# A change to a kernel

A Trainium2 kernel in Tile for eight cores. Each change is traced through the code before it is run; then its result is given, and at the end why.

## The inputs

From the reference program:

~~~python
kernel_name = 'mk_adaln_d1_jaxref_r8_0be8da'
~~~

The reference program's inputs, by name, type and shape, before any split over the cores:

~~~text
L0_attn_x: bfloat16 [8, 512, 128]
L0_attn_pre_norm_w: bfloat16 [128]
L0_attn_conv_w: bfloat16 [128, 1, 4]
L0_attn_conv_b: bfloat16 [128]
L0_attn_w_a: bfloat16 [128, 128]
L0_attn_w_i: bfloat16 [128, 128]
L0_attn_w_v: bfloat16 [128, 128]
L0_attn_out_proj_w: bfloat16 [128, 128]
L0_attn_decay_bias: bfloat16 [128]
L0_attn_ffn_norm_w: bfloat16 [128]
L0_attn_w_gate_up: bfloat16 [1024, 128]
L0_attn_w_down: bfloat16 [128, 512]
L0_ffn_gamma: bfloat16 [128]
L0_ffn_beta: bfloat16 [128]
L0_ffn_Wr: bfloat16 [128, 8]
L0_ffn_br: bfloat16 [8]
L0_ffn_W1: bfloat16 [8, 128, 512]
L0_ffn_b1: bfloat16 [8, 512]
L0_ffn_W2: bfloat16 [8, 512, 128]
L0_ffn_b2: bfloat16 [8, 128]
L0_c: bfloat16 [8, 128]
L0_wmod: bfloat16 [128, 768]
~~~

## The kernel

This version passes the check below.

~~~python
from contextlib import ExitStack
from concourse import mybir
from concourse.masks import make_identity
F32 = mybir.dt.float32
BF = mybir.dt.bfloat16
ALU = mybir.AluOpType
ACT = mybir.ActivationFunctionType
AX = mybir.AxisListType
ET = mybir.EngineType
ALL = ("core_a", "core_b", "hbm")
LNEXP = "natural_log_exp_and_others"
def input_shard_spec():
    return {"L0_attn_x": (ALL, None, None), "L0_c": (ALL, None)}
def kernel(tc, ins, outs):
    nc = tc.nc
    pe, act, dve, pool, sp = nc.tensor, nc.scalar, nc.vector, nc.gpsimd, nc.sync
    out = outs[0]
    g = lambda k: ins[k][(slice(None),) * len(ins[k].shape)]
    with ExitStack() as es:
        sb = es.enter_context(tc.sbuf_pool(name="sb", bufs=1))
        ps = es.enter_context(tc.psum_pool(name="ps", bufs=1))
        def S(shape, dt, name):
            return sb.tile(shape, dt, name=name)
        def bank(tag, bufs, shape=(128, 512), dt=F32):
            return ps.tile(list(shape), dt, name=tag, tag=tag, bufs=bufs)
        W = lambda: bank("w", 4)
        TR = lambda: bank("tr", 1, (128, 512), BF)
        HV = lambda t_, h: t_[:, 256 * h:256 * h + 256]
        es.enter_context(tc.manual_schedule(engines={ET.PE, ET.Activation, ET.DVE, ET.Pool, ET.SP}))
        def load(t_, src):
            sp.dma_start(out=t_, in_=src)
        def col(k):
            t_ = S([128, 1], BF, "c_" + k)
            src = g(k)
            load(t_[:], src.rearrange("a d -> d a") if len(src.shape) == 2 else src.rearrange("(d a) -> d a", a=1))
            return t_
        x_sb = S([128, 2, 2, 128], BF, "x_sb")
        xv = g("L0_attn_x")[0].rearrange("(h p j) d -> p h j d", p=128, j=2)
        load(x_sb[:, 0], xv[:, 0])
        cT = col("L0_c")
        wmod = S([128, 768], BF, "wmod")
        load(wmod[:, 0:256], g("L0_wmod")[:, 0:256])
        load(x_sb[:, 1], xv[:, 1])
        wq = S([128, 3, 128], BF, "wq")
        for i, k in enumerate(["L0_attn_w_v", "L0_attn_w_a", "L0_attn_w_i"]):
            load(wq[:, i, :], g(k))
        cw = S([128, 4], BF, "cw")
        load(cw[:], g("L0_attn_conv_w").rearrange("d a k -> d (a k)"))
        pnw = col("L0_attn_pre_norm_w")
        load(wmod[:, 256:768], g("L0_wmod")[:, 256:768])
        cvb = col("L0_attn_conv_b")
        dcb = col("L0_attn_decay_bias")
        wo = S([128, 128], BF, "wo")
        load(wo[:], g("L0_attn_out_proj_w"))
        wgu = S([128, 2, 4, 128], BF, "wgu")
        load(wgu[:], g("L0_attn_w_gate_up").rearrange("(h p c) d -> p h c d", h=2, c=4))
        fnw = col("L0_attn_ffn_norm_w")
        wd = S([128, 128, 4], BF, "wd")
        load(wd[:], g("L0_attn_w_down").rearrange("d (p c) -> d p c", c=4))
        w1 = S([128, 8, 128, 4], BF, "w1")
        w2 = S([128, 8, 4, 128], BF, "w2")
        b1 = S([128, 8, 4], BF, "b1")
        load(w2[:, 0:4], g("L0_ffn_W2")[0:4].rearrange("e (p c) h -> p e c h", c=4))
        load(b1[:], g("L0_ffn_b1").rearrange("e (p c) -> p e c", c=4))
        load(w2[:, 4:8], g("L0_ffn_W2")[4:8].rearrange("e (p c) h -> p e c h", c=4))
        b2 = S([8, 128], BF, "b2")
        load(b2[:], g("L0_ffn_b2"))
        load(w1[:, 0:4], g("L0_ffn_W1")[0:4].rearrange("e d (p c) -> d e p c", c=4))
        gam = col("L0_ffn_gamma")
        bet = col("L0_ffn_beta")
        wr = S([128, 8], BF, "wr")
        load(wr[:], g("L0_ffn_Wr"))
        br = S([1, 8], BF, "br")
        load(br[:], g("L0_ffn_br").rearrange("(a e) -> a e", a=1))
        load(w1[:, 4:8], g("L0_ffn_W1")[4:8].rearrange("e d (p c) -> d e p c", c=4))
        act.preload_act_table_set(LNEXP)
        om = S([128, 128], BF, "om")
        dve.memset(om[:], 1.0 / 128)
        junk = S([128, 256], BF, "junk")
        dve.memset(junk[:], 0.0)
        ident = S([128, 128], BF, "ident")
        make_identity(nc, ident[:])
        identf = S([128, 128], F32, "identf")
        pool.tensor_copy(identf[:], ident[:])
        eln = S([128, 1], F32, "eln")
        dve.memset(eln[:], 1e-5)
        erm = S([128, 1], F32, "erm")
        dve.memset(erm[:], 1e-6)
        hnT = S([128, 515], BF, "hnT")
        dve.memset(hnT[:, 0:3], 0.0)
        ones1 = S([1, 128], BF, "ones1")
        dve.memset(ones1[:], 1.0)
        ones8 = S([8, 8], F32, "ones8")
        dve.memset(ones8[:], 1.0)
        onesc = S([128, 256], F32, "onesc")
        pool.memset(onesc[:], 1.0)
        RBf = S([128, 8 * 33], BF, "RBf")
        pool.memset(RBf[:], 0.0)
        RB = RBf[:, 0:256].rearrange("p (e c q) -> p e c q", e=8, c=4)
        def warm(n, cols=256):
            t_ = bank("jk", 1)
            for _ in range(n):
                pe.matmul(t_[:, 0:cols], om[:], junk[:, 0:cols], start=True, stop=True)
        warm(13)
        xs = lambda h, j: x_sb[:, h, j, :]
        mv = S([128, 2, 2, 2], F32, "mv")
        st = S([128, 2, 2, 6], F32, "st")
        lnv = S([128, 2, 2], F32, "lnv")
        rs = S([128, 2, 2], F32, "rs")
        z = S([128, 2, 2, 128], F32, "z")
        ce_ = S([128, 1], F32, "ce_")
        sc_ = S([128, 1], BF, "sc_")
        mod = S([128, 6], F32, "mod")
        sa, ca, ga, sb_, cb, gb = [mod[:, i:i + 1] for i in range(6)]
        def stats(h):
            for j in range(2):
                dve.bn_stats(st[:, h, j, :], xs(h, j))
            for j in range(2):
                dve.bn_aggr(mv[:, h, j, :], st[:, h, j, :])
        def rstd(h):
            act.activation(lnv[:, h], mv[:, h, :, 1], ACT.Ln, bias=eln[:])
            act.activation(rs[:, h], lnv[:, h], ACT.Exp, scale=-0.5)
        hT = S([128, 512], F32, "hT")
        hb = S([128, 512], BF, "hb")
        sq = S([128, 512], BF, "sq")
        lnr = S([128, 512], F32, "lnr")
        R = S([128, 512], F32, "R")
        tj = lambda ap: ap.rearrange("d (p j) -> d j p", j=2)
        zps = [None, None]
        def znorm(h):
            for j in range(2):
                dve.tensor_scalar(z[:, h, j], xs(h, j), mv[:, h, j, 0:1], rs[:, h, j:j + 1], op0=ALU.subtract, op1=ALU.mult)
        def ztr(h):
            zps[h] = W()
            for j in range(2):
                pe.transpose(zps[h][:, j * 128:(j + 1) * 128], z[:, h, j], identf[:])
        def hmod(h):
            dve.tensor_scalar(tj(HV(hT, h)), zps[h][:, 0:256].rearrange("d (j p) -> d j p", j=2), ca, sa, op0=ALU.mult, op1=ALU.add)
        def rms(h, src, dst, eps, lnt, Rt):
            mp_ = W()
            pe.matmul(mp_[:, 0:256], om[:], HV(dst, h), start=True, stop=True)
            act.activation(HV(lnt, h), mp_[:, 0:256], ACT.Ln, bias=eps[:])
            act.activation(HV(Rt, h), HV(lnt, h), ACT.Exp, scale=-0.5)
        stats(0)
        act.activation(ce_[:], cT[:], ACT.Exp, scale=-1.0)
        rstd(0)
        dve.tensor_scalar(ce_[:], ce_[:], 1.0, None, op0=ALU.add)
        dve.reciprocal(ce_[:], ce_[:])
        dve.tensor_tensor(sc_[:], ce_[:], cT[:], op=ALU.mult)
        mp = W()
        mpb = bank("xo", 2)
        def modcol(i, o):
            one = i in (1, 4)
            pe.matmul(o, wmod[:, 128 * i:128 * i + 128], sc_[:], start=True, stop=not one)
            if one:
                pe.matmul(o, ones1[:], ones1[:, 0:1], start=False, stop=True)
        for i in range(2):
            modcol(i, mp[:, i:i + 1])
        znorm(0)
        ztr(0)
        dve.tensor_copy(mod[:, 0:2], mp[:, 0:2])
        for j in range(2):
            dve.bn_stats(st[:, 1, j, :], xs(1, j))
        for j in range(2):
            dve.bn_aggr(mv[:, 1, j, :], st[:, 1, j, :])
        rstd(1)
        hmod(0)
        act.activation(HV(sq, 0), HV(hT, 0), ACT.Square)
        wqp = TR()
        for j in range(3):
            pe.transpose(wqp[:, j * 128:(j + 1) * 128], wq[:, j, :], ident[:])
        wqT = S([128, 3, 128], BF, "wqT")
        act.copy(wqT[:].rearrange("p a b -> p (a b)"), wqp[:, 0:384])
        warm(4)
        znorm(1)
        rms(0, None, sq, erm, lnr, R)
        warm(1)
        ztr(1)
        warm(1)
        for i in range(2, 6):
            modcol(i, mpb[:, i:i + 1])
        scw = S([128, 4], F32, "scw")
        dve.tensor_tensor(scw[:], cw[:], pnw[:].to_broadcast([128, 4]), op=ALU.mult)
        wk = S([128, 4, 3, 128], BF, "wk")
        def taps(k):
            dve.tensor_scalar(wk[:, k].rearrange("p a b -> p (a b)"), wqT[:].rearrange("p a b -> p (a b)"), scw[:, k:k + 1], None, op0=ALU.mult)
        taps(0)
        hmod(1)
        act.activation(HV(sq, 1), HV(hT, 1), ACT.Square)
        taps(1)
        dve.tensor_tensor(hnT[:, 3:259], HV(hT, 0), HV(R, 0), op=ALU.mult)
        taps(2)
        taps(3)
        dve.tensor_copy(mod[:, 2:6], mpb[:, 2:6])
        bias = S([128, 3], F32, "bias")
        warm(3)
        bp = W()
        for j in range(3):
            pe.matmul(bp[:, j:j + 1], wqT[:, j, :], cvb[:], start=True, stop=True)
        rms(1, None, sq, erm, lnr, R)
        sgn = S([128, 2], F32, "sgn")
        m2 = mod[:, 2:6:3]
        pool.tensor_scalar(sgn[:], m2, 0.0, 2.0, op0=ALU.is_ge, op1=ALU.mult)
        pool.tensor_scalar(sgn[:], sgn[:], -1.0, None, op0=ALU.add)
        pool.tensor_tensor(m2, m2, sgn[:], op=ALU.mult)
        pool.tensor_scalar(m2, m2, 0.25, None, op0=ALU.max)
        pool.tensor_tensor(m2, m2, sgn[:], op=ALU.mult)
        gbc = S([128, 128], BF, "gbc")
        pool.tensor_copy(gbc[:], gb.to_broadcast([128, 128]))
        sgc = S([128, 1], BF, "sgc")
        pool.tensor_tensor(sgc[:], gb, sb_, op=ALU.mult)
        gc = S([128, 1], F32, "gc")
        pool.tensor_tensor(gc[:], gb, cb, op=ALU.mult)
        sbc = S([128, 1], BF, "sbc")
        pool.tensor_copy(sbc[:], sb_)
        Cm = S([128, 128], BF, "Cm")
        pool.tensor_tensor(Cm[:], ident[:], om[:], op=ALU.subtract)
        dga = S([128, 128], BF, "dga")
        pool.tensor_scalar(dga[:], ident[:], ga, None, op0=ALU.mult)
        for h in range(2):
            pool.tensor_copy(HV(hb, h), HV(hT, h))
        dve.tensor_copy(bias[:], bp[:, 0:3])
        dve.tensor_tensor(bias[:, 1:2], bias[:, 1:2], dcb[:], op=ALU.add)
        a = S([128, 512], F32, "a")
        ig = S([128, 512], F32, "ig")
        vb = S([128, 512], F32, "vb")
        iv = S([128, 512], F32, "iv")
        a2 = S([128, 512], F32, "a2")
        def gate(h, j, q):
            for k in range(4):
                pe.matmul(q[:, 0:256], wk[:, k, j, :], hnT[:, k + 256 * h:k + 256 * h + 256], start=(k == 0), stop=(k == 3))
            return q
        qa0 = gate(0, 1, W())
        qi0 = gate(0, 2, W())
        qv0 = gate(0, 0, bank("tr", 1))
        dve.tensor_tensor(hnT[:, 259:515], HV(hT, 1), HV(R, 1), op=ALU.mult)
        dve.tensor_scalar(HV(vb, 0), qv0[:, 0:256], bias[:, 0:1], None, op0=ALU.add)
        qa1 = gate(1, 1, W())
        qi1 = gate(1, 2, W())
        qv1 = gate(1, 0, bank("tr", 1))
        gp = bank("xo", 2)
        pe.matmul(gp[:, 0:128], gbc[:], ident[:], start=True, stop=True)
        pe.matmul(gp[0:1, 128:256], sgc[:], ident[:], start=True, stop=True)
        pe.matmul(gp[:, 256:257], Cm[:], sbc[:], start=True, stop=True)
        wop = bank("xo", 2)
        pe.matmul(wop[:, 0:128], wo[:], ident[:], start=True, stop=True)
        pe.matmul(wop[:, 128:256], wo[:], dga[:], start=True, stop=True)
        gbb = S([128, 128], BF, "gbb")
        sgb = S([1, 128], BF, "sgb")
        csb = S([128, 1], F32, "csb")
        woT = S([128, 2, 128], BF, "woT")
        act.activation(HV(a, 0), qa0[:, 0:256], ACT.Sigmoid, bias=bias[:, 1:2])
        act.activation(HV(a, 1), qa1[:, 0:256], ACT.Sigmoid, bias=bias[:, 1:2])
        act.activation(HV(ig, 0), qi0[:, 0:256], ACT.Sigmoid, bias=bias[:, 2:3])
        act.activation(HV(ig, 1), qi1[:, 0:256], ACT.Sigmoid, bias=bias[:, 2:3])
        act.preload_act_table_set("sqrt_and_others")
        ac = S([128, 512], F32, "ac")
        cd = S([128, 512], F32, "cd")
        w = S([128, 512], F32, "w_")
        s_ = S([128, 512], F32, "s_")
        rec = S([128, 512], BF, "rec")
        def decay(h):
            dve.tensor_scalar(HV(ac, h), HV(a, h), 1e-10, None, op0=ALU.max)
            for n in range(4):
                c0 = 256 * h + 64 * n
                dve.tensor_tensor_scan(cd[:, c0:c0 + 64], ac[:, c0:c0 + 64], onesc[:, 0:64], 1e10, op0=ALU.mult, op1=ALU.mult)
        for h in range(2):
            pool.tensor_tensor(HV(a2, h), HV(a, h), HV(a, h), op=ALU.mult)
        dve.tensor_scalar(HV(vb, 1), qv1[:, 0:256], bias[:, 0:1], None, op0=ALU.add)
        decay(0)
        dve.tensor_copy(gbb[:], gp[:, 0:128])
        dve.tensor_copy(csb[:], gp[:, 256:257])
        decay(1)
        for h in range(2):
            pool.tensor_tensor(HV(iv, h), HV(vb, h), HV(ig, h), op=ALU.mult)
        wguT = S([128, 2, 4, 128], BF, "wguT")
        wdT = S([128, 4, 128], BF, "wdT")
        fnwf = S([128, 1], F32, "fnwf")
        gbe = S([128, 2], F32, "gbe")
        b1f = S([128, 8, 4], F32, "b1f")
        wgp = []
        for hf in range(2):
            p_ = ps.tile([128, 512], BF, name="xo", tag="xo", bufs=2)
            wgp.append(p_)
            for c in range(4):
                pe.transpose(p_[:, c * 128:(c + 1) * 128], wgu[:, hf, c, :], ident[:])
        wdp = bank("tr", 1)
        for c in range(4):
            pe.matmul(wdp[:, c * 128:(c + 1) * 128], wd[:, :, c], dga[:], start=True, stop=True)
        warm(12)
        for h in range(2):
            act.activation(HV(w, h), HV(a2, h), ACT.Sqrt, scale=-1.0, bias=1.0)
        act.preload_act_table_set(LNEXP)
        for h in range(2):
            dve.scalar_tensor_tensor(HV(cd, h), HV(cd, h), 1.0, HV(iv, h), op0=ALU.min, op1=ALU.mult)
            if h == 0:
                dve.tensor_copy(woT[:].rearrange("p a b -> p (a b)"), wop[:, 0:256])
                dve.tensor_copy(sgb[:], gp[0:1, 128:256])
            dve.scalar_tensor_tensor(HV(s_, h), HV(w, h), 1e-4, HV(cd, h), op0=ALU.max, op1=ALU.mult)
            if h == 0:
                dve.tensor_tensor_scan(HV(rec, 0), HV(ac, 0), HV(s_, 0), 0.0, op0=ALU.mult, op1=ALU.add)
        dve.tensor_tensor_scan(HV(rec, 1), HV(ac, 1), HV(s_, 1), rec[:, 255:256], op0=ALU.mult, op1=ALU.add)
        pool.tensor_copy(gbe[:, 0:1], gam[:])
        pool.tensor_copy(gbe[:, 1:2], bet[:])
        pool.tensor_copy(b1f[:], b1[:])
        pool.tensor_copy(fnwf[:], fnw[:])
        Mcb = S([128, 128], BF, "Mcb")
        pool.tensor_scalar(RBf[:].rearrange("p (e k) -> p e k", k=33)[:, :, 0:32:8], b1[:], 0.0, None, op0=ALU.max)
        w2g = S([128, 8, 4, 128], BF, "w2g")
        for e in range(8):
            pool.tensor_tensor(w2g[:, e], w2[:, e], gbb[:].unsqueeze(1).to_broadcast([128, 4, 128]), op=ALU.mult)
        sq2 = S([128, 512], BF, "sq2")
        lnr2 = S([128, 512], F32, "lnr2")
        R2 = S([128, 512], F32, "R2")
        hn2T = S([128, 512], BF, "hn2T")
        x1s, xos = [], []
        for h in range(2):
            x1 = W()
            x1s.append(x1)
            pe.matmul(x1[:, 0:256], ident[:], HV(hb, h), start=True, stop=False)
            pe.matmul(x1[:, 0:256], woT[:, 0], HV(rec, h), start=False, stop=True)
            act.activation(HV(sq2, h), x1[:, 0:256], ACT.Square)
            warm(3)
            dve.tensor_scalar(wguT[:, h].rearrange("p a b -> p (a b)"), wgp[h][:], fnwf[:], None, op0=ALU.mult)
            rms(h, None, sq2, erm, lnr2, R2)
            warm(3)
            dve.tensor_tensor(HV(hn2T, h), x1[:, 0:256], HV(R2, h), op=ALU.mult)
        dgc = S([128, 128], BF, "dgc")
        dve.tensor_scalar(dgc[:], ident[:], gc[:], None, op0=ALU.mult)
        dve.tensor_scalar(Mcb[:], Cm[:], cb, None, op0=ALU.mult)
        dve.tensor_copy(wdT[:].rearrange("p a b -> p (a b)"), wdp[:])
        for h in range(2):
            xo = bank("xo", 2)
            xos.append(xo)
            pe.matmul(xo[:, 0:256], dga[:], HV(hb, h), start=True, stop=False)
            for j in range(2):
                pe.matmul(tj(xo[:, 0:256])[:, j, :], xs(h, j), ident[:], start=False, stop=False)
            pe.matmul(xo[:, 0:256], woT[:, 1], HV(rec, h), start=False, stop=False)
        act.preload_act_table_set("silu_and_others")
        av = S([128, 4, 512], BF, "av")
        xob = S([128, 512], BF, "xob")
        cp = bank("tr", 1)
        ces = [(e, c) for e in range(8) for c in range(4)]
        def cemm(n):
            for _ in range(n):
                e, c = ces.pop(0)
                pe.matmul(cp[0:8, 0:128], RB[:, e, c, :], w2g[:, e, c, :], start=(e + c == 0), stop=(e == 7 and c == 3))
        sq3 = S([128, 512], BF, "sq3")
        lnr3 = S([128, 512], F32, "lnr3")
        R3 = S([128, 512], F32, "R3")
        zb = S([128, 512], BF, "zb")
        sq4 = S([128, 512], BF, "sq4")
        lnr4 = S([128, 512], F32, "lnr4")
        R4 = S([128, 512], F32, "R4")
        xh = S([128, 512], BF, "xh")
        xnT = S([128, 512], BF, "xnT")
        hc, hd, m3, m4 = [None, None], [None, None], [None, None], [None, None]
        def b2_hc(h):
            hc[h] = W()
            pe.matmul(hc[h][:, 0:256], Cm[:], HV(xob, h), start=True, stop=True)
        def b2_sq3(h):
            act.activation(HV(sq3, h), hc[h][:, 0:256], ACT.Square)
            m3[h] = W()
            pe.matmul(m3[h][:, 0:256], om[:], HV(sq3, h), start=True, stop=True)
        def b2_ln3(h):
            act.activation(HV(lnr3, h), m3[h][:, 0:256], ACT.Ln, bias=eln[:])
        def b2_exp3(h):
            act.activation(HV(R3, h), HV(lnr3, h), ACT.Exp, scale=-0.5)
            dve.tensor_tensor(HV(zb, h), hc[h][:, 0:256], HV(R3, h), op=ALU.mult)
            hd[h] = W()
            pe.matmul(hd[h][:, 0:256], Mcb[:], HV(zb, h), start=True, stop=True)
        def b2_sq4(h):
            act.activation(HV(sq4, h), hd[h][:, 0:256], ACT.Square, bias=csb[:])
            m4[h] = W()
            pe.matmul(m4[h][:, 0:256], om[:], HV(sq4, h), start=True, stop=True)
        def b2_ln4(h):
            act.activation(HV(lnr4, h), m4[h][:, 0:256], ACT.Ln, bias=eln[:])
        def b2_exp4(h):
            act.activation(HV(R4, h), HV(lnr4, h), ACT.Exp, scale=-0.5)
            dve.scalar_tensor_tensor(HV(xh, h), hd[h][:, 0:256], csb[:], HV(R4, h), op0=ALU.add, op1=ALU.mult)
            dve.tensor_scalar(HV(xnT, h), HV(xh, h), gbe[:, 0:1], gbe[:, 1:2], op0=ALU.mult, op1=ALU.add)
        for h in range(2):
            for c in range(4):
                gp = W()
                pe.matmul(gp[:, 0:256], wguT[:, 0, c, :], HV(hn2T, h), start=True, stop=True)
                pe.matmul(gp[:, 256:512], wguT[:, 1, c, :], HV(hn2T, h), start=True, stop=True)
                sl = sb.tile([128, 256], F32, name="sl", tag="sl", bufs=3)
                act.activation(sl[:], gp[:, 0:256], ACT.Silu)
                dve.tensor_tensor(HV(av[:, c], h), sl[:], gp[:, 256:512], op=ALU.mult)
                if h == 1 and c == 2:
                    for c_ in range(4):
                        pe.matmul(xos[0][:, 0:256], wdT[:, c_, :], HV(av[:, c_], 0), start=False, stop=(c_ == 3))
                if h == 1 and c == 2:
                    act.copy(HV(xob, 0), xos[0][:, 0:256])
                    b2_hc(0)
        b2_sq3(0)
        act.preload_act_table_set(LNEXP)
        for c in range(4):
            pe.matmul(xos[1][:, 0:256], wdT[:, c, :], HV(av[:, c], 1), start=False, stop=(c == 3))
        warm(2)
        tk = lambda ap, h, j: tj(HV(ap, h))[:, j, :]
        cemm(4)
        b2_ln3(0)
        act.copy(HV(xob, 1), xos[1][:, 0:256])
        b2_hc(1)
        cemm(4)
        b2_exp3(0)
        b2_sq3(1)
        cemm(6)
        b2_sq4(0)
        b2_ln3(1)
        cemm(4)
        b2_ln4(0)
        b2_exp3(1)
        cemm(14)
        b2_exp4(0)
        ce = S([8, 128], F32, "ce")
        cb2 = S([8, 128], F32, "cb2")
        dd = S([8, 128], BF, "dd")
        dve.tensor_copy(ce[:], cp[0:8, 0:128])
        dve.tensor_tensor(cb2[:], b2[:], gbb[0:8, :], op=ALU.mult)
        dve.tensor_tensor(cb2[:], ce[:], cb2[:], op=ALU.add)
        tp = bank("tr", 1)
        pe.matmul(tp[0:8, 0:128], ones8[:], cb2[:], start=True, stop=True)
        dve.tensor_tensor(dd[:], tp[0:8, 0:128], ce[:], op=ALU.subtract)
        lg = S([128, 4, 8], F32, "lg")
        t8 = S([128, 4, 8], F32, "t8")
        G = S([128, 4, 8], F32, "G")
        mk = S([128, 4, 8], F32, "mk")
        sm = S([128, 4], F32, "sm")
        GT = S([8, 512], BF, "GT")
        bc = lambda ap: ap.to_broadcast([128, 2, 8])
        def router_logits(h):
            lp = bank("tr", 1)
            for j in range(2):
                pe.matmul(lp[:, j * 8:j * 8 + 8], tk(xnT, h, j), wr[:], start=True, stop=False)
                pe.matmul(lp[:, j * 8:j * 8 + 8], ones1[:], br[:], start=False, stop=True)
            s2 = slice(2 * h, 2 * h + 2)
            dve.tensor_copy(lg[:, s2].rearrange("p a b -> p (a b)"), lp[:, 0:16])
            for j in range(2):
                dve.max(t8[:, 2 * h + j], lg[:, 2 * h + j])
            dve.tensor_tensor(mk[:, s2], lg[:, s2], bc(t8[:, s2, 1:2]), op=ALU.is_ge)
            dve.tensor_tensor(lg[:, s2], lg[:, s2], bc(t8[:, s2, 0:1]), op=ALU.subtract)
        def router_exp(h):
            s2 = slice(2 * h, 2 * h + 2)
            act.activation(G[:, s2], lg[:, s2], ACT.Exp)
        def router_gates(h):
            s2 = slice(2 * h, 2 * h + 2)
            dve.reduce_sum(sm[:, s2], G[:, s2], axis=AX.X)
            dve.reciprocal(sm[:, s2], sm[:, s2])
            dve.tensor_tensor(G[:, s2], G[:, s2], mk[:, s2], op=ALU.mult)
            dve.tensor_tensor(G[:, s2], G[:, s2], bc(sm[:, s2].unsqueeze(2)), op=ALU.mult)
        h1s = {}
        osb = S([128, 4, 128], BF, "osb")
        acc = S([128, 4, 128], F32, "acc")
        def cols(hs):
            return (0, 512) if len(hs) == 2 else (256 * hs[0], 256 * hs[0] + 256)
        def up_(e, hs, on_dve=(2,), before=None):
            lo, hi = cols(hs)
            h1 = sb.tile([128, 4, 512], BF, name="h1", tag="h1", bufs=4)
            for c in range(4):
                q = W()
                pe.matmul(q[:, 0:hi - lo], w1[:, e, :, c], xnT[:, lo:hi], start=True, stop=True)
                if before is not None and before(c) is not None:
                    before(c)(1)
                if c in on_dve:
                    dve.tensor_scalar(h1[:, c, lo:hi], q[:, 0:hi - lo], b1f[:, e, c:c + 1], 0.0, op0=ALU.add, op1=ALU.max)
                else:
                    act.activation(h1[:, c, lo:hi], q[:, 0:hi - lo], ACT.Relu, bias=b1f[:, e, c:c + 1])
            h1s[e, hs] = h1
        def down(e, hs):
            h1 = h1s.pop((e, hs))
            y = bank("xo", 2)
            for h in hs:
                for j in range(2):
                    t = 2 * h + j
                    for c in range(4):
                        pe.matmul(y[:, t * 128:(t + 1) * 128], tk(h1[:, c], h, j), w2g[:, e, c, :],
                                  start=(c == 0), stop=(c == 3))
            return y
        def gating(e, hs, y):
            for h in hs:
                for j in range(2):
                    t = 2 * h + j
                    dve.scalar_tensor_tensor((osb if e == 7 else acc)[:, t], y[:, t * 128:(t + 1) * 128], G[:, t, e:e + 1],
                                             acc[:, t], op0=ALU.mult, op1=ALU.add)
        def gtr(h):
            gtp = bank("tr", 1)
            for j in range(2):
                pe.transpose(gtp[0:8, j * 128:(j + 1) * 128], G[:, 2 * h + j, :], identf[:])
            act.copy(HV(GT, h), gtp[0:8, 0:256])
        def base(h):
            bs = bank("jk", 1)
            for j in range(2):
                t = 2 * h + j
                o = bs[:, j * 128:(j + 1) * 128]
                pe.matmul(o, tk(xob, h, j), ident[:], start=True, stop=False)
                pe.matmul(o, tk(zb, h, j), dgc[:], start=False, stop=False)
                pe.matmul(o, ones1[:], sgb[:], start=False, stop=False)
                pe.matmul(o, GT[:, t * 128:(t + 1) * 128], dd[:], start=False, stop=True)
            act.copy(acc[:, 2 * h:2 * h + 2].rearrange("p a b -> p (a b)"), bs[:, 0:256])
        H0, H1, HB = (0,), (1,), (0, 1)
        b2_sq4(1)
        router_logits(0)
        up_(0, H0, (), lambda c: (None, None, b2_ln4, b2_exp4)[c])
        router_exp(0)
        up_(1, H0, (2,))
        router_gates(0)
        gtr(0)
        router_logits(1)
        up_(0, H1, ())
        router_exp(1)
        base(0)
        router_gates(1)
        y = down(0, H0)
        gating(0, H0, y)
        up_(1, H1)
        y = down(1, H0)
        gating(1, H0, y)
        gtr(1)
        base(1)
        y = down(0, H1)
        gating(0, H1, y)
        units = [(1, H1), (2, HB), (3, HB), (4, HB), (5, HB), (6, H0), (7, H0), (6, H1), (7, H1)]
        every = S([128, 2, 8, 256], BF, "every")
        for i, (e, hs) in enumerate(units):
            if i + 1 < len(units):
                up_(*units[i + 1])
            y = down(e, hs)
            gating(e, hs, y)
        with tc.collective(replica_groups=[list(range(8))], shared_outs=[every[:, 0], every[:, 1]], sems=2) as cc:
            for h in range(2):
                mine = osb[:, 2 * h:2 * h + 2].rearrange("p a b -> p (a b)")
                inc = cc.remote_dma_broadcast_einops(every[:, h], mine, remote_sem=cc.sems[h], repeat="R p f -> S p R f")
                cc.wait_inc(cc.sems[h], inc, acquire=[every[:, h]])
        for h in range(2):
            for r_ in range(0, 8, 4):
                sp.dma_start(out=out[r_:r_ + 4].rearrange("b (h p j) d -> p b h j d", h=2, j=2)[:, :, h],
                             in_=every[:, h, r_:r_ + 4, :].rearrange("p b (j d) -> p b j d", j=2))
~~~

## The check

Each version is built for the chip and then run in the instruction-level simulator with its race detector on. The run must end, and the outputs must be finite and agree with the reference within bounds. A version can fail by a data race, a semaphore race, a deadlock, NaN or inf, wrong values, a read of memory that it has not written, or a refusal by the build. The simulator fills memory that was never written with NaN and refuses most reads of bytes that still belong to an earlier tile. Tile gives a tile its slot at its first write; tiles of one tag take their slots in the order in which the code first writes them, while other ready work may be reordered; a deadlock over slots is found when the kernel is built.

## Change 1, to the kernel above

~~~diff
--- before.py
+++ after.py
@@ -186,18 +186,22 @@
             dve.tensor_scalar(wk[:, k].rearrange("p a b -> p (a b)"), wqT[:].rearrange("p a b -> p (a b)"), scw[:, k:k + 1], None, op0=ALU.mult)
         taps(0)
         hmod(1)
+        dve.tensor_copy(mod[:, 2:6], mpb[:, 2:6])
         act.activation(HV(sq, 1), HV(hT, 1), ACT.Square)
         taps(1)
         dve.tensor_tensor(hnT[:, 3:259], HV(hT, 0), HV(R, 0), op=ALU.mult)
         taps(2)
         taps(3)
-        dve.tensor_copy(mod[:, 2:6], mpb[:, 2:6])
         bias = S([128, 3], F32, "bias")
         warm(3)
         bp = W()
         for j in range(3):
             pe.matmul(bp[:, j:j + 1], wqT[:, j, :], cvb[:], start=True, stop=True)
         rms(1, None, sq, erm, lnr, R)
+        Cm = S([128, 128], BF, "Cm")
+        pool.tensor_tensor(Cm[:], ident[:], om[:], op=ALU.subtract)
+        for h in range(2):
+            pool.tensor_copy(HV(hb, h), HV(hT, h))
         sgn = S([128, 2], F32, "sgn")
         m2 = mod[:, 2:6:3]
         pool.tensor_scalar(sgn[:], m2, 0.0, 2.0, op0=ALU.is_ge, op1=ALU.mult)
@@ -206,21 +210,21 @@
         pool.tensor_scalar(m2, m2, 0.25, None, op0=ALU.max)
         pool.tensor_tensor(m2, m2, sgn[:], op=ALU.mult)
         gbc = S([128, 128], BF, "gbc")
-        pool.tensor_copy(gbc[:], gb.to_broadcast([128, 128]))
         sgc = S([128, 1], BF, "sgc")
         pool.tensor_tensor(sgc[:], gb, sb_, op=ALU.mult)
         gc = S([128, 1], F32, "gc")
         pool.tensor_tensor(gc[:], gb, cb, op=ALU.mult)
         sbc = S([128, 1], BF, "sbc")
         pool.tensor_copy(sbc[:], sb_)
-        Cm = S([128, 128], BF, "Cm")
-        pool.tensor_tensor(Cm[:], ident[:], om[:], op=ALU.subtract)
+        fnwf = S([128, 1], F32, "fnwf")
+        pool.tensor_copy(fnwf[:], fnw[:])
+        gbe = S([128, 2], F32, "gbe")
+        b1f = S([128, 8, 4], F32, "b1f")
         dga = S([128, 128], BF, "dga")
-        pool.tensor_scalar(dga[:], ident[:], ga, None, op0=ALU.mult)
-        for h in range(2):
-            pool.tensor_copy(HV(hb, h), HV(hT, h))
         dve.tensor_copy(bias[:], bp[:, 0:3])
         dve.tensor_tensor(bias[:, 1:2], bias[:, 1:2], dcb[:], op=ALU.add)
+        dve.tensor_scalar(dga[:], ident[:], ga, None, op0=ALU.mult)
+        dve.tensor_copy(gbc[:], gb.to_broadcast([128, 128]))
         a = S([128, 512], F32, "a")
         ig = S([128, 512], F32, "ig")
         vb = S([128, 512], F32, "vb")
@@ -235,9 +239,6 @@
         qv0 = gate(0, 0, bank("tr", 1))
         dve.tensor_tensor(hnT[:, 259:515], HV(hT, 1), HV(R, 1), op=ALU.mult)
         dve.tensor_scalar(HV(vb, 0), qv0[:, 0:256], bias[:, 0:1], None, op0=ALU.add)
-        qa1 = gate(1, 1, W())
-        qi1 = gate(1, 2, W())
-        qv1 = gate(1, 0, bank("tr", 1))
         gp = bank("xo", 2)
         pe.matmul(gp[:, 0:128], gbc[:], ident[:], start=True, stop=True)
         pe.matmul(gp[0:1, 128:256], sgc[:], ident[:], start=True, stop=True)
@@ -245,10 +246,15 @@
         wop = bank("xo", 2)
         pe.matmul(wop[:, 0:128], wo[:], ident[:], start=True, stop=True)
         pe.matmul(wop[:, 128:256], wo[:], dga[:], start=True, stop=True)
+        qa1 = gate(1, 1, W())
+        qi1 = gate(1, 2, W())
+        qv1 = gate(1, 0, bank("tr", 1))
         gbb = S([128, 128], BF, "gbb")
         sgb = S([1, 128], BF, "sgb")
         csb = S([128, 1], F32, "csb")
         woT = S([128, 2, 128], BF, "woT")
+        dve.tensor_copy(gbb[:], gp[:, 0:128])
+        dve.tensor_copy(woT[:].rearrange("p a b -> p (a b)"), wop[:, 0:256])
         act.activation(HV(a, 0), qa0[:, 0:256], ACT.Sigmoid, bias=bias[:, 1:2])
         act.activation(HV(a, 1), qa1[:, 0:256], ACT.Sigmoid, bias=bias[:, 1:2])
         act.activation(HV(ig, 0), qi0[:, 0:256], ACT.Sigmoid, bias=bias[:, 2:3])
@@ -266,18 +272,15 @@
                 dve.tensor_tensor_scan(cd[:, c0:c0 + 64], ac[:, c0:c0 + 64], onesc[:, 0:64], 1e10, op0=ALU.mult, op1=ALU.mult)
         for h in range(2):
             pool.tensor_tensor(HV(a2, h), HV(a, h), HV(a, h), op=ALU.mult)
+        decay(0)
         dve.tensor_scalar(HV(vb, 1), qv1[:, 0:256], bias[:, 0:1], None, op0=ALU.add)
-        decay(0)
-        dve.tensor_copy(gbb[:], gp[:, 0:128])
         dve.tensor_copy(csb[:], gp[:, 256:257])
+        dve.tensor_copy(sgb[:], gp[0:1, 128:256])
         decay(1)
         for h in range(2):
             pool.tensor_tensor(HV(iv, h), HV(vb, h), HV(ig, h), op=ALU.mult)
         wguT = S([128, 2, 4, 128], BF, "wguT")
         wdT = S([128, 4, 128], BF, "wdT")
-        fnwf = S([128, 1], F32, "fnwf")
-        gbe = S([128, 2], F32, "gbe")
-        b1f = S([128, 8, 4], F32, "b1f")
         wgp = []
         for hf in range(2):
             p_ = ps.tile([128, 512], BF, name="xo", tag="xo", bufs=2)
@@ -287,15 +290,12 @@
         wdp = bank("tr", 1)
         for c in range(4):
             pe.matmul(wdp[:, c * 128:(c + 1) * 128], wd[:, :, c], dga[:], start=True, stop=True)
-        warm(12)
+        warm(10)
         for h in range(2):
             act.activation(HV(w, h), HV(a2, h), ACT.Sqrt, scale=-1.0, bias=1.0)
         act.preload_act_table_set(LNEXP)
         for h in range(2):
             dve.scalar_tensor_tensor(HV(cd, h), HV(cd, h), 1.0, HV(iv, h), op0=ALU.min, op1=ALU.mult)
-            if h == 0:
-                dve.tensor_copy(woT[:].rearrange("p a b -> p (a b)"), wop[:, 0:256])
-                dve.tensor_copy(sgb[:], gp[0:1, 128:256])
             dve.scalar_tensor_tensor(HV(s_, h), HV(w, h), 1e-4, HV(cd, h), op0=ALU.max, op1=ALU.mult)
             if h == 0:
                 dve.tensor_tensor_scan(HV(rec, 0), HV(ac, 0), HV(s_, 0), 0.0, op0=ALU.mult, op1=ALU.add)
@@ -303,7 +303,6 @@
         pool.tensor_copy(gbe[:, 0:1], gam[:])
         pool.tensor_copy(gbe[:, 1:2], bet[:])
         pool.tensor_copy(b1f[:], b1[:])
-        pool.tensor_copy(fnwf[:], fnw[:])
         Mcb = S([128, 128], BF, "Mcb")
         pool.tensor_scalar(RBf[:].rearrange("p (e k) -> p e k", k=33)[:, :, 0:32:8], b1[:], 0.0, None, op0=ALU.max)
         w2g = S([128, 8, 4, 128], BF, "w2g")
@@ -320,10 +319,10 @@
             pe.matmul(x1[:, 0:256], ident[:], HV(hb, h), start=True, stop=False)
             pe.matmul(x1[:, 0:256], woT[:, 0], HV(rec, h), start=False, stop=True)
             act.activation(HV(sq2, h), x1[:, 0:256], ACT.Square)
-            warm(3)
+            warm(2)
             dve.tensor_scalar(wguT[:, h].rearrange("p a b -> p (a b)"), wgp[h][:], fnwf[:], None, op0=ALU.mult)
             rms(h, None, sq2, erm, lnr2, R2)
-            warm(3)
+            warm(4)
             dve.tensor_tensor(HV(hn2T, h), x1[:, 0:256], HV(R2, h), op=ALU.mult)
         dgc = S([128, 128], BF, "dgc")
         dve.tensor_scalar(dgc[:], ident[:], gc[:], None, op0=ALU.mult)
@@ -384,15 +383,16 @@
                 gp = W()
                 pe.matmul(gp[:, 0:256], wguT[:, 0, c, :], HV(hn2T, h), start=True, stop=True)
                 pe.matmul(gp[:, 256:512], wguT[:, 1, c, :], HV(hn2T, h), start=True, stop=True)
+                if h == 1 and c == 3:
+                    act.copy(HV(xob, 0), xos[0][:, 0:256])
                 sl = sb.tile([128, 256], F32, name="sl", tag="sl", bufs=3)
                 act.activation(sl[:], gp[:, 0:256], ACT.Silu)
                 dve.tensor_tensor(HV(av[:, c], h), sl[:], gp[:, 256:512], op=ALU.mult)
                 if h == 1 and c == 2:
                     for c_ in range(4):
                         pe.matmul(xos[0][:, 0:256], wdT[:, c_, :], HV(av[:, c_], 0), start=False, stop=(c_ == 3))
-                if h == 1 and c == 2:
-                    act.copy(HV(xob, 0), xos[0][:, 0:256])
-                    b2_hc(0)
+                warm(1)
+        b2_hc(0)
         b2_sq3(0)
         act.preload_act_table_set(LNEXP)
         for c in range(4):
@@ -403,26 +403,23 @@
         b2_ln3(0)
         act.copy(HV(xob, 1), xos[1][:, 0:256])
         b2_hc(1)
-        cemm(4)
+        cemm(5)
         b2_exp3(0)
         b2_sq3(1)
-        cemm(6)
+        cemm(8)
         b2_sq4(0)
         b2_ln3(1)
-        cemm(4)
+        cemm(5)
         b2_ln4(0)
         b2_exp3(1)
-        cemm(14)
+        cemm(10)
+        warm(3)
         b2_exp4(0)
+        b2_sq4(1)
+        warm(3)
         ce = S([8, 128], F32, "ce")
         cb2 = S([8, 128], F32, "cb2")
         dd = S([8, 128], BF, "dd")
-        dve.tensor_copy(ce[:], cp[0:8, 0:128])
-        dve.tensor_tensor(cb2[:], b2[:], gbb[0:8, :], op=ALU.mult)
-        dve.tensor_tensor(cb2[:], ce[:], cb2[:], op=ALU.add)
-        tp = bank("tr", 1)
-        pe.matmul(tp[0:8, 0:128], ones8[:], cb2[:], start=True, stop=True)
-        dve.tensor_tensor(dd[:], tp[0:8, 0:128], ce[:], op=ALU.subtract)
         lg = S([128, 4, 8], F32, "lg")
         t8 = S([128, 4, 8], F32, "t8")
         G = S([128, 4, 8], F32, "G")
@@ -431,7 +428,7 @@
         GT = S([8, 512], BF, "GT")
         bc = lambda ap: ap.to_broadcast([128, 2, 8])
         def router_logits(h):
-            lp = bank("tr", 1)
+            lp = bank("tr" if h else "jk", 1)
             for j in range(2):
                 pe.matmul(lp[:, j * 8:j * 8 + 8], tk(xnT, h, j), wr[:], start=True, stop=False)
                 pe.matmul(lp[:, j * 8:j * 8 + 8], ones1[:], br[:], start=False, stop=True)
@@ -484,39 +481,44 @@
                     t = 2 * h + j
                     dve.scalar_tensor_tensor((osb if e == 7 else acc)[:, t], y[:, t * 128:(t + 1) * 128], G[:, t, e:e + 1],
                                              acc[:, t], op0=ALU.mult, op1=ALU.add)
+        bss = [None, None]
         def gtr(h):
-            gtp = bank("tr", 1)
-            for j in range(2):
-                pe.transpose(gtp[0:8, j * 128:(j + 1) * 128], G[:, 2 * h + j, :], identf[:])
-            act.copy(HV(GT, h), gtp[0:8, 0:256])
+            bss[h] = bank("jk", 1)
+            for j in range(2):
+                pe.transpose(bss[h][0:8, 256 + j * 128:384 + j * 128], G[:, 2 * h + j, :], identf[:])
+            act.copy(HV(GT, h), bss[h][0:8, 256:512])
         def base(h):
-            bs = bank("jk", 1)
             for j in range(2):
                 t = 2 * h + j
-                o = bs[:, j * 128:(j + 1) * 128]
+                o = bss[h][:, j * 128:(j + 1) * 128]
                 pe.matmul(o, tk(xob, h, j), ident[:], start=True, stop=False)
                 pe.matmul(o, tk(zb, h, j), dgc[:], start=False, stop=False)
                 pe.matmul(o, ones1[:], sgb[:], start=False, stop=False)
                 pe.matmul(o, GT[:, t * 128:(t + 1) * 128], dd[:], start=False, stop=True)
-            act.copy(acc[:, 2 * h:2 * h + 2].rearrange("p a b -> p (a b)"), bs[:, 0:256])
+            act.copy(acc[:, 2 * h:2 * h + 2].rearrange("p a b -> p (a b)"), bss[h][:, 0:256])
         H0, H1, HB = (0,), (1,), (0, 1)
-        b2_sq4(1)
         router_logits(0)
-        up_(0, H0, (), lambda c: (None, None, b2_ln4, b2_exp4)[c])
+        up_(0, H0, (), lambda c: (None, b2_ln4, b2_exp4, None)[c])
         router_exp(0)
+        dve.tensor_copy(ce[:], cp[0:8, 0:128])
+        dve.tensor_tensor(cb2[:], b2[:], gbb[0:8, :], op=ALU.mult)
+        dve.tensor_tensor(cb2[:], ce[:], cb2[:], op=ALU.add)
+        tp = bank("tr", 1)
+        pe.matmul(tp[0:8, 0:128], ones8[:], cb2[:], start=True, stop=True)
+        dve.tensor_tensor(dd[:], tp[0:8, 0:128], ce[:], op=ALU.subtract)
         up_(1, H0, (2,))
         router_gates(0)
         gtr(0)
         router_logits(1)
+        base(0)
+        y = down(0, H0)
         up_(0, H1, ())
         router_exp(1)
-        base(0)
+        gating(0, H0, y)
+        y = down(1, H0)
         router_gates(1)
-        y = down(0, H0)
-        gating(0, H0, y)
+        gating(1, H0, y)
         up_(1, H1)
-        y = down(1, H0)
-        gating(1, H0, y)
         gtr(1)
         base(1)
         y = down(0, H1)
~~~

### Trace

1. Hunks in order.
 - `mod[:, 2:6]` copy moves up to just after `hmod(1)`.
 - `Cm` and the `hb` copies go earlier on Pool. `fnwf` moves up. `dga` and `gbc` go from Pool to DVE. `gbe` and `b1f` are allocated earlier.
 - `gp` and `wop` (tag `xo`) are written before `qa1`, `qi1`, `qv1`. `gbb`, `woT`, `sgb` are copied earlier, and `decay(0)` precedes `vb` half 1.
 - Warm counts change (tag `jk`), and `warm(1)` enters the feed-forward loop.
 - `act.copy(HV(xob, 0)...)` moves to c == 3, and `b2_hc(0)` moves after the loop.
 - `cemm` counts change and `b2_sq4(1)` goes earlier. The `ce`/`cb2`/`tp`/`dd` block goes after `router_exp(0)`.
 - `router_logits(0)` uses `jk`. `gtr` and `base` share one `jk` tile, `bss[h]`. `before` becomes (None, ln4, exp4, None), and the down/gating order changes.

2. The mod copy. Its source `mpb` is filled by `modcol(i, mpb[:, i:i + 1])` for i = 2..5, which precedes the new place. `hmod(1)` reads `ca`, `sa`, columns 0 and 1, so the columns are disjoint. The copy waits only on PE and on the wmod load, neither of which waits on a later DVE instruction.

3. Do `dga` and `gbc` on DVE see the clamped `ga`, `gb`? `m2 = mod[:, 2:6:3]` is columns 2 and 5. The last Pool write to `m2` is traced before both DVE lines, and dependency tracking orders them. Pool waits on DVE only for the mod copy and `hT`, both earlier on DVE. `dga` is BF from `ident` with an fp32 [128,1] scalar, and `gbc` is a broadcast SBUF copy; both are legal on VectorE.

4. Could `gp` before `qa1` lock up? PE goes qv0, gp, wop, qa1, qi1, qv1. `gp` needs `gbc` (DVE, before the second `hnT` write), and `sgc`, `sbc`, `Cm` (Pool). `wop` needs `dga` (DVE, also before). DVE then does `hnT[:, 259:515]` (needs R half 1 from ACT), `vb` half 0 (qv0, earlier on PE), `gbb` (gp), `woT` (wop). Every wait points backwards.
 Tag `xo`, two slots: mpb, gp, wop, wgp0, wgp1. `wop` can take mpb's slot once the mod copy is done. `wgp0` needs a slot freed by gp or wop: the readers `gbb`, `csb`, `sgb`, `woT` all stand on DVE and wait on nothing PE issues after `qv1`. PE issues `wgp0` after `qv1`, so the order holds.

5. Tag `tr`: qv0, qv1, wdp, cp, tp, lp(1). `qv1` needs `vb` half 0 done. `wdp` needs `vb` half 1, now behind `decay(0)`; that waits for the sigmoid of `qa0`, which needs `bias` and early PE work. `cp` needs the `wdT` copy, unchanged.

6. Names. `gbb`, `sgb`, `csb`, `woT` are allocated before the moved copies. `fnwf`, `gbe`, `b1f` are allocated earlier under the same names. `Cm` is written before `gp` and before `Mcb`. `sgb` and `woT` each keep exactly one copy, and `fnwf` keeps one, reading the loaded `fnw`.

7. Feed-forward loop. At h = 1, c = 2, PE closes `xos[0]` with `stop=(c_ == 3)`. At h = 1, c = 3, ACT copies it to `xob` after PE's gate matmuls; the copy needs no later PE result. `b2_hc(0)` follows and reads the written half. Each `warm(1)` takes the single `jk` slot, whose earlier user has only PE accesses.

8. `cemm` counts: 4+5+8+5+10 = 32, as many as `ces` holds; the last is (7,3), which carries stop. `cp` is not touched by other groups in between, since warm uses `jk` and the rest use `w` or `xo`.

9. Tag `w` (four slots) in the tail: hc0, m30, hc1, hd0, m31, m40, hd1, m41, q0, q1, q2, q3. m31 can take hc0's slot (freed by `zb` half 0), m40 can take m30's, and hd1 can take hc1's (freed by the `zb` it needs anyway). m41 can take hd0's: `xh` half 0 is in `b2_exp4(0)`, now just before `b2_sq4(1)`. So hd0 is freed without a later PE instruction.
 Does q2 wait for ever, as the `b2_exp4` that frees hd1 is written after the q2 matmul? ACT runs relu q0, ln4, relu q1, exp4, relu q2. The exp needs ln4 and m41, and DVE's `xh` needs that exp; none needs q2. Even if q2 must take hd1's slot, it comes free.

10. `router_logits(0)` in `jk`: the prior owner is a warm tile with PE writes only. While `cp` still owns `tr`, nothing else asks for `tr` until `tp`. The `tp` matmul stands on PE after q3; it needs `cb2`, after `ce` on DVE. Then `dd` reads `tp`. PE's next `tr` user is lp(1), later, and the DVE read of `tp` is earlier in queue order than lp(1)'s reads.

11. `bss[h]`: transposes write rows 0:8, columns 256:512; ACT copies them to `GT`; `base` then writes columns 0:256 with start=True. Could PE write the bank while ACT reads it, a collision the Trainium skill's PSUM page calls an error even at disjoint columns? It is one tile in one bank, and Tile serialises a same-bank pair of two engines, so base's first matmul waits for the `GT` copy. The start flag clears bits, not data, and `GT` has been read by then. The j = 1 start clears the bits of j = 0's finished group, whose data stay. Column bounds: 256+128 to 384+128 = 512, inside the bank. Dtypes are fp32 throughout the transpose.

12. Is `bss[0]` overwritten too early? `jk` order: lp(0), bss[0], bss[1]. `bss[0]` waits for the `lg` copy. `bss[1]` waits for `act.copy(acc...)` of half 0, and `base(0)` is before `gtr(1)` on PE. No warm comes between `gtr` and `base`.

13. Router and expert order. PE: up(1,H0), gtr(0), lp(1), base(0), down(0,H0), up(0,H1), down(1,H0), up(1,H1), gtr(1), base(1). DVE: dd, relu c = 2, gates(0), logits(1), gating(0,H0), gates(1), gating(1,H0), relu c = 2 of up(1,H1). ACT: GT, acc half 0, relus of (0,H1), exp(1). `base(0)` needs `dd` and `GT`, both earlier. Gating(0,H0) needs y and `acc`, written by `base(0)`. gates(1) needs exp(1), whose `lg` comes before gating(0,H0) on DVE. There is no cycle.
 `h1` has four slots and its first writes keep their order; (2,HB) follows the release of (0,H0). y tiles: y00 and y10 replace xos[0] and xos[1], already copied to `xob`; y01 follows gating(0,H0).

14. Values: each gating still runs after its half's `acc` base, and expert order per half is 0, 1, 2 and on. `xnT` half 1 is written inside up(0,H0), before logits(1) and up(0,H1).

15. No fault was met. The riskiest new access is the shared `bss` bank, closed by same-tile bank ordering and by `act.copy(HV(GT, h), bss[h][0:8, 256:512])` standing before `base`. Next is q2's slot, closed by exp4 preceding relu q2 on ACT. The forecast is a pass.

Verdict before the run: it passes the check (chance of passing: 91 in 100).

### Result

The version passed the check.

## Why change 1 passed

A near version deadlocked:

~~~text
concourse.bass_interp.DeadlockException: Deadlock detected!
Tile tr_663 (needed by I-664, InstMatmult from kernel.py::433) is waiting for a slot of tag 'tr' (without tag= or offset=, a tile's tag is its name) of pool 'ps' (bufs=1); all of that tag's slots are held by tr_494.
If the tiles on a line above must be live at the same time, raise bufs= for their tag or give some of them another tag.
Core 0, ins I-665, InstMatmult from kernel.py::434 deadlocked waiting for instruction I-664, InstMatmult from kernel.py::433 to start in instruction I-665
[cut]
~~~

From that version to this one:

~~~diff
--- before.py
+++ after.py
@@ -429,5 +429,5 @@
         bc = lambda ap: ap.to_broadcast([128, 2, 8])
         def router_logits(h):
-            lp = bank("tr", 1)
+            lp = bank("tr" if h else "jk", 1)
             for j in range(2):
                 pe.matmul(lp[:, j * 8:j * 8 + 8], tk(xnT, h, j), wr[:], start=True, stop=False)
@@ -504,5 +504,5 @@
         dve.tensor_tensor(cb2[:], b2[:], gbb[0:8, :], op=ALU.mult)
         dve.tensor_tensor(cb2[:], ce[:], cb2[:], op=ALU.add)
-        tp = bank("jk", 1)
+        tp = bank("tr", 1)
         pe.matmul(tp[0:8, 0:128], ones8[:], cb2[:], start=True, stop=True)
         dve.tensor_tensor(dd[:], tp[0:8, 0:128], ce[:], op=ALU.subtract)
~~~

It could most easily have broken at the single `tr` slot. This change moves `dve.tensor_copy(ce[:], cp[0:8, 0:128])`, the last reader of `cp = bank("tr", 1)`, from before the router to after `router_exp(0)`. Any new `tr` tile first written in between waits for that copy.

The line that keeps it right is `lp = bank("tr" if h else "jk", 1)`. For h = 0 the logits go to `jk`, last held by a warm tile that only PE writes.

In the near version `lp = bank("tr", 1)` stood there. Its message says tile `tr_663`, needed by matmul I-664, waits for a `tr` slot (bufs=1) held by `tr_494`. By the hunk header at 429, line 433 is the first matmul of `router_logits`, so `tr_663` is an `lp`. An `lp` for h = 1 would wait only for the earlier `lg` copy of h = 0, so this is the `lp` of `router_logits(0)`, and the `tr` tile first written before it is `cp`. The cycle: `lp` waits for the `ce` copy to release `cp`; the `ce` copy stands on DVE behind `dve.tensor_copy(lg[:, s2]...)`, which reads `lp`.

The rule, from the code's `bufs` and the message, is that a tag with one slot gives it to a new tile only after the old tile's last access, and, where `tc.manual_schedule` fixes the engine's order as here, that access must not stand behind a reader of the new tile. With the deadlock Tile gives no program, so nothing reaches a chip.

The trace in hindsight. The forecast was right. Step 10 decided it: "nothing else asks for `tr` until `tp`" is the fact that matters, though the cycle it avoids is not spelled out, and step 15 ranks the shared `bss` bank as riskiest instead.

Step 3 is false in "Pool waits on DVE only for the mod copy and `hT`": `Cm` also reads `om`, which `dve.memset(om[:], 1.0 / 128)` writes; that is earlier on DVE, so harmless.

Step 5 is false in its list "qv0, qv1, wdp, cp, tp, lp(1)": `wqp = TR()` comes first, so seven tiles use `tr`, not six.

The `cemm` sum recounts to 32. The pass settles the slot doubts of steps 4, 5, 9 and 12 for the checker; step 11's bank order is not run on a chip.

To carry over. When a change moves the last read of a tile in a one-slot tag later, list each tile of that tag first written between the old and new place, and check that the moved read does not stand behind a reader of such a tile on its engine.
